# Moving the attention accumulation of the steady-state rows from VectorE to ScalarE and GpSimd

A Trainium2 kernel in raw Bass, reviewed for correctness before it was run.

## The reference

~~~python
import numpy as np
import jax
import jax.numpy as jnp
def _softmax(x, axis=-1):
    return jax.nn.softmax(x, axis=axis)
def _gelu(x):
    return jax.nn.gelu(x, approximate=True)
def _silu(x):
    return jax.nn.silu(x)
def _sigmoid(x):
    return jax.nn.sigmoid(x)
def _layernorm(x, axis=-1, eps=1e-05):
    m = jnp.mean(x, axis=axis, keepdims=True)
    v = jnp.var(x, axis=axis, keepdims=True)
    return (x - m) / jnp.sqrt(v + eps)
def _scatter_add(tgt, idx, src, axis=0):
    return tgt.at[idx].add(src)
def _segment_sum(src, seg, n):
    return jax.ops.segment_sum(src, seg, n)
kernel_name = 'mk_adj_resnorm_d2_adj_r2_a21315'
def setup_inputs(seed: int=0):
    np.random.seed(seed)
    _w = jnp.asarray
    def _rec_inputs():
        import jax
        import jax.numpy as jnp
        _gk = jax.random.key(seed)
        x = -0.000929 + 1 * jax.random.normal(jax.random.fold_in(_gk, 1), (4096, 128), jnp.float32)
        _a = jax.random.bernoulli(jax.random.fold_in(_gk, 2), 0.000976562, (4096, 4096))
        _af = _a.astype(jnp.float32)
        adj = _af
        return (x, adj)
    x, adj = _rec_inputs()
    def _L0_gnn_setup():
        import jax, jax.numpy as jnp
        import numpy as np
        N, D = (4096, 128)
        EDGE_PROB = 0.005
        COS_EPS = 1e-08
        key = jax.random.key(seed)
        kx, ka = jax.random.split(key)
        x = jax.random.normal(kx, (N, D), dtype=jnp.float32)
        adj = (jax.random.uniform(ka, (N, N)) < EDGE_PROB).astype(jnp.float32)
        return {'t': jnp.float32(0.0), 'x': x, 'adj': adj, 'alpha': jnp.float32(0.5), 'beta': jnp.float32(1.0)}
    _L0_gnn_all = _L0_gnn_setup()
    _L0_gnn_in = {k: v for k, v in _L0_gnn_all.items() if k in ('t', 'alpha', 'beta')}
    del _L0_gnn_all
    def _L1_gnn_setup():
        import jax, jax.numpy as jnp
        import numpy as np
        N = 8192
        IN_DIM = 128
        OUT_DIM = 128
        key = jax.random.key(seed)
        k1, k2, k3 = jax.random.split(key, 3)
        X = jax.random.normal(k1, (N, IN_DIM), dtype=jnp.float32)
        adjm = jax.random.uniform(k2, (N, N), dtype=jnp.float32)
        stdv = float(np.sqrt(2.0 / (IN_DIM + OUT_DIM)))
        weights = jax.random.uniform(k3, (IN_DIM, OUT_DIM), dtype=jnp.float32, minval=-stdv, maxval=stdv)
        return {'X': X, 'adjm': adjm, 'weights': weights}
    _L1_gnn_all = _L1_gnn_setup()
    _L1_gnn_in = {k: v for k, v in _L1_gnn_all.items() if k in ('weights',)}
    del _L1_gnn_all
    return {'x': x, 'adj': adj, 'L0_gnn_t': _L0_gnn_in['t'], 'L0_gnn_alpha': _L0_gnn_in['alpha'], 'L0_gnn_beta': _L0_gnn_in['beta'], 'L1_gnn_weights': _L1_gnn_in['weights']}
def reference(x, adj, L0_gnn_t, L0_gnn_alpha, L0_gnn_beta, L1_gnn_weights):
    import jax
    import jax.numpy as jnp
    def _L0_gnn_ref(t, x, adj, alpha, beta):
        import jax, jax.numpy as jnp
        import numpy as np
        N, D = (4096, 128)
        EDGE_PROB = 0.005
        COS_EPS = 1e-08
        deg = jnp.clip(adj.sum(axis=1), 1.0)
        dis = deg ** (-0.5)
        adj_norm = dis[:, None] * adj * dis[None, :]
        diffusion = adj_norm @ x - x
        norms = jnp.maximum(jnp.linalg.norm(x, axis=-1), COS_EPS)
        sim = x @ x.T / (norms[:, None] * norms[None, :])
        attn = jax.nn.softmax(beta * sim * adj, axis=1)
        attn = jax.lax.stop_gradient(attn)
        return diffusion + jax.nn.sigmoid(alpha) * (attn @ x - x)
    def _L1_gnn_ref(X, adjm, weights):
        import jax, jax.numpy as jnp
        import numpy as np
        N = 8192
        IN_DIM = 128
        OUT_DIM = 128
        XW = jnp.matmul(X, weights)
        Y = jnp.matmul(adjm, XW)
        return jax.nn.relu(Y)
    x = _layernorm(x + _L0_gnn_ref(L0_gnn_t, x, adj, L0_gnn_alpha, L0_gnn_beta), axis=-1)
    x = _layernorm(x + _L1_gnn_ref(x, adj, L1_gnn_weights), axis=-1)
    return x
_drawn_inputs = setup_inputs
def setup_inputs(seed=0):
    import zlib
    import numpy as np
    out = dict(_drawn_inputs(seed))
    spreads = {}
    factors = {}
    for name, (base, spread) in spreads.items():
        noise = np.random.default_rng([zlib.crc32(name.encode()), seed]).standard_normal(out[name].shape)
        drawn = base * np.exp(spread * noise) if base else spread * noise
        out[name] = jnp.asarray(drawn.astype(out[name].dtype))
    for name, factor in factors.items():
        out[name] = (out[name] * factor).astype(out[name].dtype)
    return out
~~~

## The kernel before

This version passed the check below.

Parts that the change does not touch are left out, as marked.

~~~python
from contextlib import ExitStack
import concourse.bass as bass
from concourse import mybir
ALU = mybir.AluOpType
ACT = mybir.ActivationFunctionType
AX = mybir.AxisListType
F32 = mybir.dt.float32
F16 = mybir.dt.float16
F8 = mybir.dt.float8e4
U8 = mybir.dt.uint8
U32 = mybir.dt.uint32
I32 = mybir.dt.int32
P = 128
K = 4
BANK = 512
BYTE_ONE = 64
BYTE_F8 = 2.0
XN_SCALE = 64.0
E_SCALE = 4096.0
X_SCALE = 4096.0
W_SCALE = 128.0
LN_EPS = 1e-5
MIN_NORM = 1e-8
LOWEST = -3.0e38
def two_layer_gnn(nc, x, adj, alpha, beta, weights, out):
    N, D = x.shape
    R = N // P
    B = R // K
    CH = 1024
    C = N // CH
    TC = CH // P
    H = N // BANK
    TH = BANK // P
    LAG = 3
    TB = 4
    EXP_ORDER = (2, 3, 0, 1)
    ATTEND_ORDER = (0, 4, 1, 5, 2, 6, 3, 7)
    X_ORDER = (0, 2, 1, 3)
    LAST_EXP = (0, 2, 3, 1)
    G = 4
    assert D == P and C == 4 and H == 8 and R == 32 and B == 8
    with ExitStack() as ctx:
        def sb(name, shape, dt):
            return ctx.enter_context(nc.sbuf_tensor(name, shape, dt))
        def psum(name, shape, dt):
            return ctx.enter_context(nc.psum_tensor(name, shape, dt))
        def sem(name):
            return ctx.enter_context(nc.semaphore(name))
        packT = sb("packT", [P, R, CH // K], U32)
        stage = sb("stage", [P, G, N // K], U32)
        land = sb("land", [P, C, CH], F32)
        x_keep = sb("x_keep", [P, R, D], F32)
        adj_bytes = sb("adj_bytes", [P, 2, N], U8)
        x_parts = sb("x_parts", [P, R, 2 * D], F16)
        xn_parts = sb("xn_parts", [P, 2, N], F16)
        xn_signed = sb("xn_signed", [P, 2, 2, P], F16)
        y_parts = sb("y_parts", [P, R, 2, D], F16)
        scores = sb("scores", [P, 2, N], F32)
        u = sb("u", [P, R, D], F32)
        eT_parts = sb("eT_parts", [P, TB, 2, BANK], F16)
        e_parts = sb("e_parts", [P, 2, 2, CH], F16)
        eTx = sb("eTx", [P, 2, 2, 2 * TC, P], F16)
        ident = sb("ident", [P, P], F32)
        col = sb("col", [P, 30], F32)
        packed = sb("packed", [P, 2, CH // K], U32)
        norm = sb("norm", [P, R], F32)
        norm_r = sb("norm_r", [P, R], F32)
        deg = sb("deg", [P, C, R], F32)
        deg_unit = sb("deg_unit", [P, C], F32)
        dis = sb("dis", [P, R], F32)
        dis_out = sb("dis_out", [P, R], F32)
        cmax = sb("cmax", [P, 2, H], F32)
        csum = sb("csum", [P, 2, C], F32)
        stats = sb("stats", [P, 6], F32)
        mv = sb("mv", [P, 2, 2], F32)
        def c(n):
            return col[:, n:n + 1]
        alpha_c, beta_c, e_alpha, sigma, _, abs_beta = (c(n) for n in range(6))
        neg_max = [c(6), c(29)]
        total, r_total, gain = (c(n) for n in range(7, 10))
        attn_scale, x_up, dif_scale, w_up, w_down, eps_c = (c(n) for n in range(10, 16))
        great = col[:, 16:18]
        pow2 = col[:, 18:20]
        rpow2 = col[:, 20:22]
        std = col[:, 22:24]
        sign_beta, top = c(24), c(25)
        table_loads = [c(26), c(27), c(28)]
        rstd = sb("rstd", [P, 2], F32)
        ps_s = psum("ps_s", [P, 2, BANK], F32)
        ps_e = psum("ps_e", [P, 4, BANK], F32)
# ... lines 91 to 108 left out
        xnt_lo = sem("xnt_lo")
        sign_done = sem("sign_done")
        signed = sem("signed")
        top_done = sem("top_done")
# ... lines 113 to 120 left out
        x_hi = sem("x_hi")
        x_lo = sem("x_lo")
        u_init = sem("u_init")
        cast_done = sem("cast_done")
        pack_step = sem("pack_step")
        packed_done = sem("packed_done")
        adj_turned = sem("adj_turned")
        adj_stored = sem("adj_stored")
        s_done = sem("s_done")
        scores_done = sem("scores_done")
        max_done = sem("max_done")
        exp_done = sem("exp_done")
        e_turned = sem("e_turned")
        e_hi = sem("e_hi")
        e_lo = sem("e_lo")
        ex_hi = sem("ex_hi")
        ex_lo = sem("ex_lo")
        ex_turned = [sem(f"ex_turned{n}") for n in range(2)]
        attn_part = sem("attn_part")
        u_half = sem("u_half")
        attn_read = sem("attn_read")
        total_done = sem("total_done")
        deg_step = sem("deg_step")
        deg_done = sem("deg_done")
        deg_root = sem("deg_root")
        dis_done = sem("dis_done")
        y_done = sem("y_done")
        y_hi = sem("y_hi")
        y_lo = sem("y_lo")
        staged = sem("staged")
        rows_done = sem("rows_done")
        sums_read = sem("sums_read")
        hi_added = sem("hi_added")
        bn_done = sem("bn_done")
        var_done = sem("var_done")
        std_done = sem("std_done")
        rstd_done = sem("rstd_done")
        x1_done = sem("x1_done")
        x1_turned = sem("x1_turned")
        x1_kept = sem("x1_kept")
        out_done = sem("out_done")
        x1t_done = sem("x1t_done")
        xw_done = sem("xw_done")
# ... lines 164 to 178 left out
        xw_ps = [ps_acc, ps_at]
        attn_ps = [ps_acc[:, :], ps_e[:, 3, :]]
        sum_ps = [ps_s[:, 0, :], ps_s[:, 1, :], ps_e[:, 2, :], ps_e[:, 3, :]]
        wts_early = eT_parts[:, 0, 0, 0:2 * P].bitcast(F32)
# ... lines 183 to 192 left out
        def _(sp):
# ... lines 194 to 198 left out
            def turn_ex(r, q, n):
                sp.wait_ge(ex_lo, 2 * r + (n + 1))
                sp.dma_start_transpose(eTx[:, q, n, :, :],
                                       e_parts[:, n, :, :].rearrange("p a j -> p (a j)")).wait_op(
                                           x_loaded[0], 16, "sem-ge").then_inc(ex_turned[n], 16)
            for i in range(C):
                land_piece(0, 0, i)
# ... lines 206 to 239 left out
        def _(pool):
            nc.gpsimd.memset(ones2, 1.0)
            nc.gpsimd.memset(ident[:, :], 0.0).then_inc(ident_zero, 1)
            pool.wait_ge(ident_zero, 1)
            nc.gpsimd.affine_select(out=ident[:, :], in_=ident[:, :], compare_op=ALU.not_equal, fill=1.0, base=0,
                                    pattern=[[-1, P]], channel_multiplier=1).then_inc(ident_done, 1)
            def unit_rows(q):
                pool.wait_ge(rnorm_done, q + 1)
                nc.gpsimd.tensor_tensor(
                    early[:, q * CH:(q + 1) * CH].rearrange("p (r d) -> p r d", d=D), x_keep[:, q * TC:(q + 1) * TC, :],
                    norm_r[:, q * TC:(q + 1) * TC].unsqueeze(2).to_broadcast([P, TC, D]),
                    ALU.mult).then_inc(xn_done[q], 1)
            def sign_block(r, q, first=False):
                if not first:
                    pool.wait_ge(s_done, r * H - H)
                nc.gpsimd.tensor_tensor(xn_signed[:, q, :, :], xn_parts[:, :, bass.ds(r * P, P)],
                                        sign_beta.unsqueeze(2).to_broadcast([P, 2, P]), ALU.mult).then_inc(signed, 1)
            def pack(r, q, first=False):
                pool.wait_ge(cast_done, r * C + C)
                if not first:
                    pool.wait_ge(adj_turned, r - 1)
                nc.gpsimd.tensor_tensor(packed[:, q, :], words[q][:, 0, :], words[q][:, 1, :],
                                        ALU.add).then_inc(pack_step, 1)
                pool.wait_ge(pack_step, 2 * r + 1)
                nc.gpsimd.tensor_tensor(packed[:, q, :], packed[:, q, :], words[q][:, 2, :],
                                        ALU.add).then_inc(pack_step, 1)
                pool.wait_ge(pack_step, 2 * r + 2)
                nc.gpsimd.tensor_tensor(packed[:, q, :], packed[:, q, :], words[q][:, 3, :],
                                        ALU.add).then_inc(packed_done, 1)
            def ex_high(r, q, n, first=False, place=0):
                pool.wait_ge(exp_done, r * C + (n + 1 + place))
                if not first:
                    pool.wait_ge(ex_turned[n], r * 16)
                nc.gpsimd.tensor_scalar(e_parts[:, n, 0, :], scores[:, q, (n + 2) * CH:(n + 3) * CH], E_SCALE, 1.0,
                                        ALU.mult, ALU.mult).wait_op(sign_done, 1, "sem-ge").then_inc(ex_hi, 1)
            def x_scale(n):
                q = X_ORDER[n]
                nc.gpsimd.tensor_scalar(u[:, q * TC:(q + 1) * TC, :], x_keep[:, q * TC:(q + 1) * TC, :], x_up, 1.0,
                                        ALU.mult, ALU.mult).then_inc(x_scaled, 1)
            def x_split(n):
                q = X_ORDER[n]
                x_scale(n)
                nc.gpsimd.tensor_scalar(x_parts[:, q * TC:(q + 1) * TC, 0:D], x_keep[:, q * TC:(q + 1) * TC, :], x_up, 1.0,
                                        ALU.mult, ALU.mult).then_inc(x_hi, 1)
                pool.wait_ge(x_scaled, n + 1)
                pool.wait_ge(x_hi, n + 1)
                nc.gpsimd.tensor_tensor(x_parts[:, q * TC:(q + 1) * TC, D:2 * D], u[:, q * TC:(q + 1) * TC, :],
                                        x_parts[:, q * TC:(q + 1) * TC, 0:D], ALU.subtract).then_inc(x_lo, 1)
            def minus_x(q):
                pool.wait_ge(x_lo, C)
                nc.gpsimd.tensor_scalar(u[:, q * TC:(q + 1) * TC, :], x_keep[:, q * TC:(q + 1) * TC, :], sigma, -1.0,
                                        ALU.mult, ALU.mult).then_inc(u_init, 1)
            for i in range(C):
                nc.gpsimd.memset(deg_unit[:, i:i + 1], float(1 << i) / BYTE_ONE).then_inc(deg_step, 1)
            unit_rows(1)
            unit_rows(2)
            pool.wait_ge(sign_done, 1)
            pool.wait_ge(xnt_lo, 1)
            sign_block(0, 0, first=True)
            sign_block(1, 1, first=True)
            pool.wait_ge(scales_done, 1)
            x_split(0)
            x_split(1)
            pack(0, 0, first=True)
            ex_high(0, 0, 0, first=True)
            ex_high(0, 0, 1, first=True)
            sign_block(2, 0)
            x_split(2)
            x_split(3)
            ex_high(1, 1, 0)
            pack(1, 1, first=True)
            ex_high(1, 1, 1)
            sign_block(3, 1)
            pool.wait_ge(sigma_done, 1)
            for q in range(C):
                minus_x(q)
            pack(2, 0)
            ex_high(2, 0, 0)
            ex_high(2, 0, 1)
            with pool.Fori(2, R - 5, 2) as r:
                sign_block(r + 2, 0)
                pack(r + 1, 1)
                ex_high(r + 1, 1, 0)
                ex_high(r + 1, 1, 1)
                sign_block(r + 3, 1)
                pack(r + 2, 0)
                ex_high(r + 2, 0, 0)
                ex_high(r + 2, 0, 1)
            sign_block(R - 2, 0)
            pack(R - 3, 1)
            ex_high(R - 3, 1, 0)
            ex_high(R - 3, 1, 1)
            sign_block(R - 1, 1)
            pack(R - 2, 0)
            pool.wait_ge(cast_done, C * R)
            pool.wait_ge(deg_step, C)
            nc.gpsimd.tensor_tensor(deg[:, :, :], deg[:, :, :], deg_unit[:, :].unsqueeze(2).to_broadcast([P, C, R]),
                                    ALU.mult).then_inc(deg_step, 1)
            pool.wait_ge(deg_step, C + 1)
            nc.gpsimd.tensor_tensor(deg[:, 0:2, :], deg[:, 0:2, :], deg[:, 2:4, :], ALU.add).then_inc(deg_step, 1)
            pool.wait_ge(deg_step, C + 2)
            nc.gpsimd.tensor_tensor(dis[:, :], deg[:, 0, :], deg[:, 1, :], ALU.add).then_inc(deg_step, 1)
            pool.wait_ge(deg_step, C + 3)
            nc.gpsimd.tensor_scalar(dis[:, :], dis[:, :], 1.0, 1.0, ALU.mult, ALU.max).then_inc(deg_done, 1)
            ex_high(R - 2, 0, 0)
            ex_high(R - 2, 0, 1)
            pack(R - 1, 1)
            pool.wait_ge(dis_done, 1)
            def y_rows(q):
                y_q = x_keep[:, q * TC:(q + 1) * TC, :]
                nc.gpsimd.tensor_tensor(y_q, y_q, norm_r[:, q * TC:(q + 1) * TC].unsqueeze(2).to_broadcast([P, TC, D]),
                                        ALU.mult).then_inc(y_done, 1)
            y_rows(0)
            y_rows(1)
            y_rows(2)
            ex_high(R - 1, 1, 0, place=1)
# ... lines 356 to 358 left out
        def _(act):
            def squares(q):
                act.wait_ge(x_loaded[q], 16)
                nc.scalar.activation(early[:, q * CH:(q + 1) * CH],
                                     x_keep[:, q * TC:(q + 1) * TC, :].rearrange("p r d -> p (r d)"),
                                     ACT.Square).then_inc(squares_done, 1)
            def block_squares(q):
                act.wait_ge(x_loaded[q], 16)
                for r in range(q * TC, (q + 1) * TC):
                    ins = nc.scalar.activation(early[:, r * P:(r + 1) * P], x_keep[:, r, :], ACT.Square,
                                               accum_out=norm[:, r:r + 1])
                ins.then_inc(squares_done, 1)
            def norm_root(q):
                act.wait_ge(norms2_done, q + 1)
                nc.scalar.activation(norm[:, q * TC:(q + 1) * TC], norm[:, q * TC:(q + 1) * TC], ACT.Sqrt,
                                     scale=1.0 / (XN_SCALE * XN_SCALE)).then_inc(root_done, 1)
            def cast(r, q, i, first=False):
                if not first:
                    act.wait_ge(packed_done, r - 1)
                act.wait_ge(land_full[i], r * 16 + 16)
                nc.scalar.activation(adj_bytes[:, q, i * CH:(i + 1) * CH], land[:, i, :], ACT.Copy,
                                     scale=float(BYTE_ONE >> i), accum_out=deg[:, i, bass.ds(r, 1)]).then_inc(cast_done, 1)
            act.dma_start(alpha_c, alpha.rearrange("(a o) -> a o", o=1).to_broadcast([P, 1])).then_inc(small_loaded, 16)
            act.dma_start(beta_c, beta.rearrange("(a o) -> a o", o=1).to_broadcast([P, 1])).then_inc(small_loaded, 16)
            act.dma_start(wts_early, weights).then_inc(w_loaded, 16)
            act.wait_ge(eps_set, 1)
            nc.scalar.activation(table_loads[0], eps_c, ACT.Sqrt)
            def turned_high(g):
                act.wait_ge(xnt_turned, g + 1)
                nc.scalar.activation(xn_parts[:, 0, g * BANK:(g + 1) * BANK], ps_e[:, g % 4, :],
                                     ACT.Copy).then_inc(xnt_hi, 1)
            def unit_half(q, a):
                if a == 0:
                    act.wait_ge(rnorm_done, q + 1)
                for r in range(q * TC + a * TC // 2, q * TC + (a + 1) * TC // 2):
                    ins = nc.scalar.activation(early[:, r * P:(r + 1) * P], x_keep[:, r, :], ACT.Copy,
                                               scale=norm_r[:, r:r + 1])
                ins.then_inc(xn_done[q], 1)
            squares(0)
# ... lines 398 to 409 left out
            turned_high(3)
            cast(0, 0, 0, first=True)
            turned_high(4)
            turned_high(5)
            cast(0, 0, 1, first=True)
            turned_high(6)
            turned_high(7)
            act.wait_ge(small_loaded, 32)
            nc.scalar.activation(e_alpha, alpha_c, ACT.Exp, scale=-1.0).then_inc(alpha_exp, 1)
            cast(0, 0, 2, first=True)
            cast(0, 0, 3, first=True)
            cast(1, 1, 0, first=True)
            cast(1, 1, 1, first=True)
            def exps(r, q, i, order=EXP_ORDER):
                if i == order[0]:
                    act.wait_ge(max_done, r + 1)
                piece = scores[:, q, i * CH:(i + 1) * CH]
                nc.scalar.activation(piece, piece, ACT.Exp, bias=neg_max[q], scale=abs_beta,
                                     accum_out=csum[:, q, i:i + 1]).then_inc(exp_done, 1)
            def e_high(r, b, start=False):
                act.wait_ge(e_turned, r * TB + (b + 1))
                if not start:
                    act.wait_ge(attn_part, r * H + (ATTEND_ORDER.index(b) + 1 - H))
                nc.scalar.activation(eT_parts[:, b, 0, :], ps_e[:, b % 2, :], ACT.Copy,
                                     scale=E_SCALE).then_inc(e_hi, 1)
            def row(r, q, start=False):
                for h in range(H):
                    if h % 2 == 0:
                        e_high(r, h // 2, start)
                    if h < C:
                        cast(r + 2, q, h)
                    else:
                        exps(r + 1, 1 - q, EXP_ORDER[h - C])
            exps(0, 0, 2)
            exps(0, 0, 3)
            exps(0, 0, 0)
            cast(1, 1, 2, first=True)
            exps(0, 0, 1)
            cast(1, 1, 3, first=True)
            row(0, 0, start=True)
            row(1, 1)
            with act.Fori(2, R - 3, 2) as r:
                row(r, 0)
                row(r + 1, 1)
            def y_high(q):
                act.wait_ge(y_done, q + 1)
                nc.scalar.activation(y_parts[:, q * TC:(q + 1) * TC, 0, :], x_keep[:, q * TC:(q + 1) * TC, :],
                                     ACT.Copy).then_inc(y_hi, 1)
            e_high(R - 2, 0)
            act.wait_ge(deg_done, 1)
            nc.scalar.activation(dis[:, :], dis[:, :], ACT.Sqrt).then_inc(deg_root, 1)
            nc.scalar.activation(table_loads[1], eps_c, ACT.Exp)
            e_high(R - 2, 1)
            y_high(0)
            e_high(R - 2, 2)
            exps(R - 1, 1, 0, LAST_EXP)
            exps(R - 1, 1, 2, LAST_EXP)
            e_high(R - 2, 3)
            exps(R - 1, 1, 3, LAST_EXP)
            e_high(R - 1, 0)
            exps(R - 1, 1, 1, LAST_EXP)
            e_high(R - 1, 1)
# ... lines 472 to 477 left out
            def root(r, q, base):
                act.wait_ge(var_done, r + (base + 1))
                nc.scalar.activation(std[:, q:q + 1], var[q], ACT.Sqrt, bias=eps_c).then_inc(std_done, 1)
            def turned_out(r, n):
                act.wait_ge(x1_done, r + 1)
                nc.scalar.activation(u[:, r, :], x1_now[:, n, :], ACT.Copy).then_inc(x1_kept, 1)
                act.wait_ge(x1_turned, r + 1)
                nc.scalar.activation(x1t[:, n % 2, :], ps_s[:, n % 2, 0:P], ACT.Copy).then_inc(x1t_done, 1)
            def xw_high(r, n):
                act.wait_ge(xw_done, r + 1)
                nc.scalar.activation(x_parts[:, r, 0:D], xw_ps[n % 2][:, 0:P], ACT.Copy,
                                     scale=w_up).then_inc(xw_hi, 1)
            def step(r, n, lag):
                if lag >= 5:
# ... lines 492 to 504 left out
            def sum_high(r, n):
                act.wait_ge(rows_done, r + (R + 1))
                nc.scalar.activation(summed[:, n % 2, :], ps_e[:, n, 0:D], ACT.Copy, scale=w_down).then_inc(hi_scaled, 1)
            sum_high(0, 0)
            for r in range(1, G):
# ... lines 510 to 517 left out
        def _(dve):
# ... lines 519 to 525 left out
            def norms2(q):
# ... lines 527 to 531 left out
                nc.vector.tensor_scalar(norm[:, q * TC:(q + 1) * TC], norm[:, q * TC:(q + 1) * TC],
                                        MIN_NORM * MIN_NORM, None, ALU.max).then_inc(norms2_done, 1)
            def rnorm(q):
                dve.wait_ge(root_done, q + 1)
# ... lines 536 to 548 left out
            link(nc.vector.tensor_scalar(sign_beta, sign_beta, -1.0, None, ALU.add))
            nc.vector.tensor_scalar(abs_beta, beta_c, sign_beta, None, ALU.mult).then_inc(sign_done, 1)
            norms2(0)
            norms2(1)
# ... lines 553 to 573 left out
            link(nc.vector.reciprocal(rpow2, pow2))
            nc.vector.tensor_scalar(x_up, rpow2[:, 0:1], X_SCALE / XN_SCALE, None, ALU.mult).then_inc(scales_done, 1)
            for g in range(4, H):
                xnt_low(g)
            def store_adj(r):
                dve.wait_ge(adj_turned, r + 1)
                nc.vector.tensor_copy(packT[:, r, :], ps_at[:, 0:CH // K].bitcast(U32)).then_inc(adj_stored, 1)
            def mask(r, q, h, start=False):
                dve.wait_ge(s_done, r * H + (h + 1))
                if not start and h < TB:
# ... lines 584 to 588 left out
                nc.vector.tensor_tensor_reduce(
# ... lines 590 to 592 left out
                    1.0 / (XN_SCALE * XN_SCALE * (BYTE_ONE >> (h // 2))), LOWEST, ALU.mult, ALU.max, cmax[:, q, h:h + 1]
                ).wait_op(sign_done, 1, "sem-ge").then_inc(scores_done, 1)
            def row_max(r, q):
                dve.wait_ge(scores_done, r * H + H)
                nc.vector.tensor_reduce(top, cmax[:, q, :], AX.X, ALU.max, negate=True).then_inc(top_done, 1)
                dve.wait_ge(top_done, r + 1)
                nc.vector.tensor_scalar(neg_max[q], top, abs_beta, None, ALU.mult).then_inc(max_done, 1)
            def e_low(r, b):
                dve.wait_ge(e_hi, r * TB + (b + 1))
                nc.vector.scalar_tensor_tensor(eT_parts[:, b, 1, :], ps_e[:, b % 2, :], E_SCALE,
                                               eT_parts[:, b, 0, :], ALU.mult, ALU.subtract).then_inc(e_lo, 1)
            def ex_low(r, q, n):
                dve.wait_ge(ex_hi, 2 * r + (n + 1))
                nc.vector.scalar_tensor_tensor(e_parts[:, n, 1, :], scores[:, q, (n + 2) * CH:(n + 3) * CH], E_SCALE,
                                               e_parts[:, n, 0, :], ALU.mult, ALU.subtract).then_inc(ex_lo, 1)
            def attn_add(r, q):
                dve.wait_ge(attn_part, r * H + H)
                dve.wait_ge(total_done, 3 * r + 3)
                nc.vector.scalar_tensor_tensor(u[:, r, :], attn_ps[q][:, 0:D], gain, u[:, r, :],
                                               ALU.mult, ALU.add).then_inc(u_half, 1)
                dve.wait_ge(u_half, r + 1)
                nc.vector.scalar_tensor_tensor(u[:, r, :], attn_ps[q][:, D:2 * D], gain, u[:, r, :],
                                               ALU.mult, ALU.add).then_inc(attn_read, 1)
            def total_step(r, q, n, start=False):
                if n == 0:
                    dve.wait_ge(exp_done, r * C + C)
                    ins = nc.vector.tensor_reduce(total, csum[:, q, :], AX.X, ALU.add)
                elif n == 1:
                    dve.wait_ge(total_done, 3 * r + 1)
                    ins = nc.vector.reciprocal(r_total, total)
                else:
                    dve.wait_ge(total_done, 3 * r + 2)
                    if not start:
                        dve.wait_ge(attn_read, r)
                    ins = nc.vector.tensor_scalar(gain, r_total, attn_scale, None, ALU.mult)
                ins.then_inc(total_done, 1)
            for h in range(H):
                mask(0, 0, h, start=True)
            row_max(0, 0)
            dve.wait_ge(alpha_exp, 1)
            link(nc.vector.tensor_scalar(sigma, e_alpha, 1.0, None, ALU.add))
            nc.vector.reciprocal(sigma, sigma).then_inc(sigma_done, 1)
            dve.wait_ge(sigma_done, 1)
            link(nc.vector.tensor_scalar(w_up, rpow2[:, 1:2], W_SCALE, None, ALU.mult))
            link(nc.vector.tensor_scalar(w_down, pow2[:, 1:2], 1.0 / (W_SCALE * BYTE_F8), None, ALU.mult))
            link(nc.vector.tensor_scalar(dif_scale, pow2[:, 0:1], XN_SCALE / (X_SCALE * BYTE_F8), None, ALU.mult))
            link(nc.vector.tensor_scalar(attn_scale, pow2[:, 0:1], sigma, XN_SCALE / (X_SCALE * E_SCALE),
                                         ALU.mult, ALU.mult))
            for h in range(C - 1):
                mask(1, 1, h, start=True)
            ex_low(0, 0, 0)
            mask(1, 1, C - 1, start=True)
            def stage_block(r, n, pieces=range(C)):
                for i in pieces:
                    nc.vector.tensor_scalar(stage[:, bass.ds(n, 1), i * CH // K:(i + 1) * CH // K], packT[:, bass.ds(r, 1), :], i,
                                            BYTE_ONE * 0x01010101, ALU.logical_shift_left,
                                            ALU.bitwise_and).then_inc(staged, 1)
            def degrees():
                dve.wait_ge(deg_root, 1)
                link(nc.vector.reciprocal(dis[:, :], dis[:, :]))
                nc.vector.tensor_scalar(norm_r[:, :], dis[:, :], x_up, None, ALU.mult).then_inc(dis_done, 1)
                nc.vector.tensor_scalar(dis_out[:, :], dis[:, :], dif_scale, None, ALU.mult).then_inc(dis_done, 1)
            def y_low(q):
                dve.wait_ge(y_hi, q + 1)
                nc.vector.tensor_tensor(y_parts[:, q * TC:(q + 1) * TC, 1, :], x_keep[:, q * TC:(q + 1) * TC, :],
                                        y_parts[:, q * TC:(q + 1) * TC, 0, :], ALU.subtract).then_inc(y_lo, 1)
            def row(r, q, start=False, second=False, spread=None):
                for h in range(H):
                    if h < C:
                        mask(r + 1, 1 - q, h + C, start)
                    else:
                        mask(r + 2, q, h - C)
                    if h % 2 == 0:
                        e_low(r, h // 2)
                    if h == 1:
                        ex_low(r, q, 1)
                    if h == 3:
                        row_max(r + 1, 1 - q)
                    if h == 3 and spread:
                        stage_block(spread[0], spread[0], (spread[1],))
                    if h == 5 and not start:
                        if second:
                            dve.wait_ge(u_init, C)
                        attn_add(r - 1, 1 - q)
                    if h == 6:
                        store_adj(r)
                    if h == 7:
                        ex_low(r + 1, 1 - q, 0)
                    if h in (3, 4, 6):
                        total_step(r, q, (3, 4, 6).index(h), start)
            row(0, 0, start=True)
            row(1, 1, second=True)
            with dve.Fori(2, R - 15, 2) as r:
                row(r, 0)
                row(r + 1, 1)
            for n in range(C * (G - 1)):
                row(R - 14 + n, n % 2, spread=(n // C, n % C))
            mask(R - 1, 1, 4)
            degrees()
            e_low(R - 2, 0)
            mask(R - 1, 1, 5)
            ex_low(R - 2, 0, 1)
            mask(R - 1, 1, 6)
            mask(R - 1, 1, 7)
            row_max(R - 1, 1)
            e_low(R - 2, 1)
            total_step(R - 2, 0, 0)
            total_step(R - 2, 0, 1)
            attn_add(R - 3, 1)
            total_step(R - 2, 0, 2)
            store_adj(R - 2)
            e_low(R - 2, 2)
            y_low(0)
            e_low(R - 2, 3)
            dve.wait_ge(adj_stored, R - 1)
            ex_low(R - 1, 1, 0)
            e_low(R - 1, 0)
            ex_low(R - 1, 1, 1)
            e_low(R - 1, 1)
            y_low(1)
            attn_add(R - 2, 0)
            store_adj(R - 1)
            e_low(R - 1, 2)
            y_low(2)
            e_low(R - 1, 3)
            y_low(3)
            for n in range(3):
                total_step(R - 1, 1, n)
            stage_block(3, 3)
            attn_add(R - 1, 1)
            dve.wait_ge(dis_done, 2)
            dve.wait_ge(adj_stored, R)
            def spread(r, q, base):
                dve.wait_ge(relu_done if base else sums_read, r + 1)
                nc.vector.bn_stats(stats[:, :], u[:, r, :]).wait_op(sign_done, 1, "sem-ge").then_inc(bn_done, 1)
                dve.wait_ge(bn_done, r + (base + 1))
                nc.vector.bn_aggr(mv[:, q, :], stats[:, :]).wait_op(sign_done, 1, "sem-ge").then_inc(var_done, 1)
            def head0(r, n, first=False):
                ps = sum_ps[n] if first else ps_e[:, n, :]
                nc.vector.scalar_tensor_tensor(u[:, r, :], ps[:, 0:D], dis_out[:, bass.ds(r, 1)], u[:, r, :],
                                               ALU.mult, ALU.add).then_inc(hi_added, 1)
                dve.wait_ge(hi_added, r + 1)
                nc.vector.scalar_tensor_tensor(u[:, r, :], ps[:, D:2 * D], dis_out[:, bass.ds(r, 1)], u[:, r, :],
                                               ALU.mult, ALU.add).then_inc(sums_read, 1)
                spread(r, n % 2, 0)
            def head1(r, n):
                dve.wait_ge(hi_scaled, r + 1)
                nc.vector.scalar_tensor_tensor(summed[:, n % 2, :], ps_e[:, n, D:2 * D], w_down, summed[:, n % 2, :],
                                               ALU.mult, ALU.add).then_inc(sums_read, 1)
                dve.wait_ge(sums_read, r + (R + 1))
                nc.vector.scalar_tensor_tensor(u[:, r, :], summed[:, n % 2, :], 0.0, u[:, r, :],
                                               ALU.max, ALU.add).then_inc(relu_done, 1)
                spread(r, n % 2, R)
            def normalise(r, n, base, wait=True):
                q = n % 2
                dve.wait_ge(std_done, r + (base + 1))
                nc.vector.reciprocal(rstd[:, q:q + 1], std[:, q:q + 1]).then_inc(rstd_done, 1)
                dve.wait_ge(rstd_done, r + (base + 1))
                if base == 0 and wait:
                    dve.wait_ge(x1_turned, r - 3)
                    dve.wait_ge(x1_kept, r - 3)
# ... lines 754 to 795 left out
        def _(pe):
# ... lines 797 to 801 left out
            def turn_rows(g):
# ... lines 803 to 809 left out
                ins.then_inc(xnt_turned, 1)
            def turn_adj(r, q, first=False):
                if first:
                    pe.wait_ge(scales_done, 1)
# ... lines 814 to 819 left out
                ins.then_inc(adj_turned, 1)
            def cosines(r, q, h, start=False):
                if start:
                    pe.wait_ge(xnt_lo, max(h + 1, 6) if h >= 2 else h + 1)
# ... lines 824 to 833 left out
                ins.then_inc(s_done, 1)
            def turn_e(r, q, b, start=False, order=EXP_ORDER):
                if b % 2 == 0:
                    pe.wait_ge(exp_done, r * C + (order.index(b // 2) + 1))
# ... lines 838 to 843 left out
                ins.then_inc(e_turned, 1)
            def attend(r, q, k, start=False, early=False, order=ATTEND_ORDER):
                b = order[k]
                if b < TB:
# ... lines 848 to 850 left out
                if k == 0 and not early:
                    pe.wait_ge(attn_read, r - 1)
                if start:
                    pe.wait_ge(x_lo, X_ORDER.index(b // 2) + 1)
                for n in range(TH):
# ... lines 856 to 863 left out
                    ins = nc.tensor.matmul(attn_ps[q][:, 0:D], lo, x_parts[:, t, 0:D],
                                           start=False, stop=(k == H - 1 and n == TH - 1), skip_group_check=True)
                ins.then_inc(attn_part, 1)
            y_tiles = [y_parts[:, t, :, :] for t in range(R)]
            xw_tiles = [x_parts[:, t, :] for t in range(R)]
            def sums(r, i):
# ... lines 870 to 876 left out
                if i == C - 1:
                    ins.then_inc(rows_done, 1)
            def row(r, q, start=False, second=False):
                for h in range(H):
                    if h % 2 == 0:
# ... lines 882 to 958 left out
            def whole_row(r, n, y, layer):
                pe.wait_ge(staged, r * C + (layer * R * C + C))
                pe.wait_ge(sums_read, r + (layer * R + 1 - G))
                for t in range(R):
                    ins = add_tile(n, stage8[n], t, y)
                    if t == 0:
                        ins.wait_op(ident_done, 1, "sem-ge")
                    if layer == 0 and t == R // 2:
                        turn_x1(r - G, n)
# ... lines 968 to 970 left out
            for i in range(C):
                sums(2, i)
            pe.wait_ge(attn_read, R)
            for i in range(C):
                sums(3, i)
# ... lines 976 to 1005 left out
_INS = ["x", "adj", "L0_gnn_alpha", "L0_gnn_beta", "L1_gnn_weights"]
def kernel(**inputs):
# ... lines 1008 to 1013 left out
    for name in _INS:
        a = _np.ascontiguousarray(inputs[name])
        arrays[f"in_{name}"] = a
        args.append(nc.dram_tensor(f"in_{name}", a.shape, _mybir.dt.from_np(a.dtype), kind="ExternalInput").ap())
    res = nc.dram_tensor("out_0", (4096, 128), _mybir.dt.float32, kind="ExternalOutput").ap()
# ... lines 1019 to 1022 left out
~~~

## The change

The change takes work off VectorE in the attention loop of layer 0. For rows 0 to R-4, ScalarE evacuates the attention product from PSUM into a new SBUF tile `attn_sb`, applying the softmax gain on the way, and GpSimd adds the high and low halves into `u`. New semaphores `attn_half` and `attn_added` order the two GpSimd adds and the reuse of `attn_sb`. The last three rows keep the fused VectorE path, and VectorE waits for all the GpSimd adds before it goes on to layer 0's output.

~~~diff
--- before.py
+++ after.py
@@ -61,8 +61,9 @@
         e_parts = sb("e_parts", [P, 2, 2, CH], F16)
         eTx = sb("eTx", [P, 2, 2, 2 * TC, P], F16)
         ident = sb("ident", [P, P], F32)
         col = sb("col", [P, 30], F32)
+        attn_sb = sb("attn_sb", [P, 2 * D], F32)
         packed = sb("packed", [P, 2, CH // K], U32)
         norm = sb("norm", [P, R], F32)
         norm_r = sb("norm_r", [P, R], F32)
         deg = sb("deg", [P, C, R], F32)
@@ -138,8 +139,10 @@
         ex_turned = [sem(f"ex_turned{n}") for n in range(2)]
         attn_part = sem("attn_part")
         u_half = sem("u_half")
         attn_read = sem("attn_read")
+        attn_half = sem("attn_half")
+        attn_added = sem("attn_added")
         total_done = sem("total_done")
         deg_step = sem("deg_step")
         deg_done = sem("deg_done")
         deg_root = sem("deg_root")
@@ -284,8 +287,15 @@
                 pool.wait_ge(x_scaled, n + 1)
                 pool.wait_ge(x_hi, n + 1)
                 nc.gpsimd.tensor_tensor(x_parts[:, q * TC:(q + 1) * TC, D:2 * D], u[:, q * TC:(q + 1) * TC, :],
                                         x_parts[:, q * TC:(q + 1) * TC, 0:D], ALU.subtract).then_inc(x_lo, 1)
+            def attn_add(r):
+                pool.wait_ge(attn_read, r + 1)
+                nc.gpsimd.tensor_tensor(u[:, bass.ds(r, 1), :], u[:, bass.ds(r, 1), :], attn_sb[:, 0:D].unsqueeze(1),
+                                        ALU.add).wait_op(sign_done, 1, "sem-ge").then_inc(attn_half, 1)
+                pool.wait_ge(attn_half, r + 1)
+                nc.gpsimd.tensor_tensor(u[:, bass.ds(r, 1), :], u[:, bass.ds(r, 1), :], attn_sb[:, D:2 * D].unsqueeze(1),
+                                        ALU.add).wait_op(sign_done, 1, "sem-ge").then_inc(attn_added, 1)
             def minus_x(q):
                 pool.wait_ge(x_lo, C)
                 nc.gpsimd.tensor_scalar(u[:, q * TC:(q + 1) * TC, :], x_keep[:, q * TC:(q + 1) * TC, :], sigma, -1.0,
                                         ALU.mult, ALU.mult).then_inc(u_init, 1)
@@ -315,23 +325,29 @@
                 minus_x(q)
             pack(2, 0)
             ex_high(2, 0, 0)
             ex_high(2, 0, 1)
+            pool.wait_ge(u_init, C)
+            attn_add(0)
             with pool.Fori(2, R - 5, 2) as r:
                 sign_block(r + 2, 0)
                 pack(r + 1, 1)
                 ex_high(r + 1, 1, 0)
                 ex_high(r + 1, 1, 1)
+                attn_add(r - 1)
                 sign_block(r + 3, 1)
                 pack(r + 2, 0)
                 ex_high(r + 2, 0, 0)
                 ex_high(r + 2, 0, 1)
+                attn_add(r)
             sign_block(R - 2, 0)
             pack(R - 3, 1)
             ex_high(R - 3, 1, 0)
             ex_high(R - 3, 1, 1)
+            attn_add(R - 5)
             sign_block(R - 1, 1)
             pack(R - 2, 0)
+            attn_add(R - 4)
             pool.wait_ge(cast_done, C * R)
             pool.wait_ge(deg_step, C)
             nc.gpsimd.tensor_tensor(deg[:, :, :], deg[:, :, :], deg_unit[:, :].unsqueeze(2).to_broadcast([P, C, R]),
                                     ALU.mult).then_inc(deg_step, 1)
@@ -431,10 +447,19 @@
                 if not start:
                     act.wait_ge(attn_part, r * H + (ATTEND_ORDER.index(b) + 1 - H))
                 nc.scalar.activation(eT_parts[:, b, 0, :], ps_e[:, b % 2, :], ACT.Copy,
                                      scale=E_SCALE).then_inc(e_hi, 1)
-            def row(r, q, start=False):
+            def attn_out(r, q, first=False):
+                act.wait_ge(attn_part, r * H + H)
+                if not first:
+                    act.wait_ge(attn_added, r)
+                act.wait_ge(total_done, 3 * r + 3)
+                nc.scalar.activation(attn_sb[:, :], attn_ps[q][:, 0:2 * D], ACT.Copy,
+                                     scale=gain).then_inc(attn_read, 1)
+            def row(r, q, start=False, second=False):
                 for h in range(H):
+                    if h == 4 and not start:
+                        attn_out(r - 1, 1 - q, second)
                     if h % 2 == 0:
                         e_high(r, h // 2, start)
                     if h < C:
                         cast(r + 2, q, h)
@@ -446,9 +471,9 @@
             cast(1, 1, 2, first=True)
             exps(0, 0, 1)
             cast(1, 1, 3, first=True)
             row(0, 0, start=True)
-            row(1, 1)
+            row(1, 1, second=True)
             with act.Fori(2, R - 3, 2) as r:
                 row(r, 0)
                 row(r + 1, 1)
             def y_high(q):
@@ -655,9 +680,9 @@
             def y_low(q):
                 dve.wait_ge(y_hi, q + 1)
                 nc.vector.tensor_tensor(y_parts[:, q * TC:(q + 1) * TC, 1, :], x_keep[:, q * TC:(q + 1) * TC, :],
                                         y_parts[:, q * TC:(q + 1) * TC, 0, :], ALU.subtract).then_inc(y_lo, 1)
-            def row(r, q, start=False, second=False, spread=None):
+            def row(r, q, start=False, spread=None):
                 for h in range(H):
                     if h < C:
                         mask(r + 1, 1 - q, h + C, start)
                     else:
@@ -669,20 +694,16 @@
                     if h == 3:
                         row_max(r + 1, 1 - q)
                     if h == 3 and spread:
                         stage_block(spread[0], spread[0], (spread[1],))
-                    if h == 5 and not start:
-                        if second:
-                            dve.wait_ge(u_init, C)
-                        attn_add(r - 1, 1 - q)
                     if h == 6:
                         store_adj(r)
                     if h == 7:
                         ex_low(r + 1, 1 - q, 0)
                     if h in (3, 4, 6):
                         total_step(r, q, (3, 4, 6).index(h), start)
             row(0, 0, start=True)
-            row(1, 1, second=True)
+            row(1, 1)
             with dve.Fori(2, R - 15, 2) as r:
                 row(r, 0)
                 row(r + 1, 1)
             for n in range(C * (G - 1)):
@@ -718,8 +739,9 @@
             y_low(3)
             for n in range(3):
                 total_step(R - 1, 1, n)
             stage_block(3, 3)
+            dve.wait_ge(attn_added, R - 3)
             attn_add(R - 1, 1)
             dve.wait_ge(dis_done, 2)
             dve.wait_ge(adj_stored, R)
             def spread(r, q, base):
~~~

## The check

The check is the build for the chip, then a run in the instruction-level simulator with its race detector on. The run must end, and the outputs must be finite and agree with the reference within bounds. The ways it can end:

A. it passes
B. a data race: two accesses to the same memory (SBUF, PSUM or DRAM) that nothing orders, a PSUM bank conflict among them
C. a semaphore race: a wait that different increments can meet, or an increment or clear that is not ordered with a wait and can change what the wait sees
D. deadlock or hang: instructions wait on each other for ever, whether the build finds the cycle, the simulator stops, or the run times out
E. NaN or inf turns up in an output or on the way
F. wrong values: finite, but they differ from the reference by more than the check allows
G. a read of memory that was never written or still holds another tile's data, or an access out of bounds
H. the build refuses the kernel: no space, an operand or instruction that the hardware rules do not allow, or a check of the builder such as low-precision accumulation
I. the chip stops the program with an error

## The review, before the run

**Rows covered.** ScalarE calls `attn_out(r - 1, ...)` in every row but the first. Its rows run from 1 to R-3, since `Fori(2, R - 3, 2)` ends with r = 28 and row 29. That covers 0..28.

GpSimd calls `attn_add(0)`, then r-1 and r for r = 2, 4, ..., 26, which is 1..26, then R-5 = 27 and R-4 = 28. Both engines cover 29 rows. VectorE keeps 29, 30 and 31. No row is lost or doubled.

**`attn_sb`.** ScalarE writes row r after `act.wait_ge(attn_added, r)`. GpSimd reads after `pool.wait_ge(attn_read, r + 1)`. One slot is enough, and the order is closed both ways.

**`gain`.** VectorE rewrites it for row r after `dve.wait_ge(attn_read, r)`. ScalarE reads it after `total_done` reaches 3r+3. Safe.

**`attn_ps`.** TensorE restarts a bank after `pe.wait_ge(attn_read, r - 1)`, and `attn_read` now follows ScalarE's read. The other parity is in another bank. Safe.

**`attn_read` with two producers.** ScalarE supplies 29 increments and VectorE would supply 3. Before its first, VectorE passes `total_step(R - 3, ...)`, which waits for 29. The increments are ordered, and the planned total is R.

**`u`.** GpSimd waits `u_init` before its first add and `attn_half` between the two adds. VectorE's removed `u_init` wait is covered through `ex_hi` and `attn_read`, which follow GpSimd's own wait. The final `dve.wait_ge(attn_added, R - 3)` asks for 29, which GpSimd supplies.

**ScalarE position.** `attn_out(r - 1)` sits before `e_high(r, 2)`, so ScalarE waits there for the whole of row r-1's `attn_part`. VectorE's `e_low(r, 2)` then stalls too. The `e_high(r, 0)` and `e_high(r, 1)` results and the casts of row r+2 are already issued by then. A cycle looks unlikely, but the order of TensorE's `row` is not shown.

**Space and operands.** `attn_sb` adds 1 KiB per partition. The visible tensors come to about 222 KiB with it, under the 224 KiB that the Trainium skill's SBUF page gives as active. It is tight, but the previous version already exceeded the 208 KiB figure and built. GpSimd touches only SBUF.

**`u_half`, the least trusted place.** VectorE's own `attn_add(r, q)` is untouched by the diff. It still does `.then_inc(u_half, 1)` on the first add and then `dve.wait_ge(u_half, r + 1)`.

That absolute count was right when VectorE ran rows 0..31, because row r's first add was increment r+1. The only visible increment of `u_half` is in this function. An increment in hidden code would have broken the old one-to-one count.

Now the first call on VectorE is `attn_add(R - 3, 1)`, with r = 29. Its first add raises `u_half` from 0 to 1, and the next line waits for 30. The 29 earlier increments went with the removed row calls. GpSimd's replacement counts on `attn_half`, not `u_half`. Even all three remaining calls would bring it only to 3.

VectorE therefore stops for good in the tail. `attn_read` stays at 29, so `total_step(R - 2, 0, 2)` and `e_low(R - 2, 2)` are never reached. TensorE's `pe.wait_ge(attn_read, R)` cannot pass, and no output row is written. The wait should have been rebased by R-3, or the counter advanced for the moved rows.

Nothing found before that point gives a race, and the numerics change only in rounding.

Chances: A 2%, B 3%, C 1%, D 90%, E 0%, F 1%, G 0%, H 3%, I 0%.

Forecast: D

## The result

The version deadlocked.

~~~text
DeadlockException: Deadlock detected!
simulate(): machine quiescent with 22 timeline(s) still parked — deadlock:
  core 0 I-2403: parked on SemWait { wait: SyncWait { sync_type: semaphore, id: 157, ant_name: Some("u_half"), wait_mode: sem_ge_imm, wait_value: Some(30), wait_reg: None }, receive_overhead_ns: 7 }
  core 0 I-2405: parked on DeviceAcquire { device: Engine { engine: DVE, component: WAIT_STAGE }, role: OTHER, parts: DeviceParts { mask: 65535, mode: 0 } }
  core 0 I-283: parked on SemWait { wait: SyncWait { sync_type: semaphore, id: 153, ant_name: Some("ex_lo"), wait_mode: sem_ge_imm, wait_value: Some(63), wait_reg: None }, receive_overhead_ns: 0 }
  core 0 I-4029: parked on DeviceAcquire { device: Engine { engine: PE, component: WAIT_STAGE }, role: OTHER, parts: DeviceParts { mask: 65535, mode: 0 } }
  core 0 I-4029: parked on SemWait { wait: SyncWait { sync_type: semaphore, id: 151, ant_name: Some("e_lo"), wait_mode: sem_ge_imm, wait_value: Some(123), wait_reg: None }, receive_overhead_ns: 29 }
  core 0 I-4030: parked on DeviceAcquire { device: Engine { engine: PE, component: WAIT_STAGE }, role: OTHER, parts: DeviceParts { mask: 65535, mode: 0 } }
  core 0 I-4031: parked on DeviceAcquire { device: Engine { engine: PE, component: WAIT_STAGE }, role: OTHER, parts: DeviceParts { mask: 65535, mode: 0 } }
  core 0 I-4032: parked on DeviceAcquire { device: Engine { engine: PE, component: WAIT_STAGE }, role: OTHER, parts: DeviceParts { mask: 65535, mode: 0 } }
  core 0 I-4033: parked on DeviceAcquire { device: Engine { engine: PE, component: WAIT_STAGE }, role: OTHER, parts: DeviceParts { mask: 65535, mode: 0 } }
  core 0 I-4034: parked on DeviceAcquire { device: Engine { engine: PE, component: WAIT_STAGE }, role: OTHER, parts: DeviceParts { mask: 65535, mode: 0 } }
  core 0 I-4035: parked on DeviceAcquire { device: Engine { engine: PE, component: WAIT_STAGE }, role: OTHER, parts: DeviceParts { mask: 65535, mode: 0 } }
  core 0 I-4036: parked on DeviceAcquire { device: Engine { engine: PE, component: WAIT_STAGE }, role: OTHER, parts: DeviceParts { mask: 65535, mode: 0 } }
  core 0 I-4868: parked on SemWait { wait: SyncWait { sync_type: semaphore, id: 96, ant_name: Some("barrier_Pool_Activation_PE_DVE_SP_gather"), wait_mode: sem_ge_imm, wait_value: Some(4), wait_reg: None }, receive_overhead_ns: 8 }
  core 0 I-938: parked on SemWait { wait: SyncWait { sync_type: semaphore, id: 149, ant_name: Some("e_turned"), wait_mode: sem_ge_imm, wait_value: Some(125), wait_reg: None }, receive_overhead_ns: 4 }
  Core 0: DVE waits for an instruction of its own.
[cut]
~~~

## The repair

A later version passed the same check. Against the failing version:

~~~diff
--- before.py
+++ after.py
@@ -629,19 +629,19 @@
             def ex_low(r, q, n):
                 dve.wait_ge(ex_hi, 2 * r + (n + 1))
                 nc.vector.scalar_tensor_tensor(e_parts[:, n, 1, :], scores[:, q, (n + 2) * CH:(n + 3) * CH], E_SCALE,
                                                e_parts[:, n, 0, :], ALU.mult, ALU.subtract).then_inc(ex_lo, 1)
             def attn_add(r, q):
                 dve.wait_ge(attn_part, r * H + H)
                 dve.wait_ge(total_done, 3 * r + 3)
                 nc.vector.scalar_tensor_tensor(u[:, r, :], attn_ps[q][:, 0:D], gain, u[:, r, :],
                                                ALU.mult, ALU.add).then_inc(u_half, 1)
-                dve.wait_ge(u_half, r + 1)
+                dve.wait_ge(u_half, r + 4 - R)
                 nc.vector.scalar_tensor_tensor(u[:, r, :], attn_ps[q][:, D:2 * D], gain, u[:, r, :],
                                                ALU.mult, ALU.add).then_inc(attn_read, 1)
             def total_step(r, q, n, start=False):
                 if n == 0:
                     dve.wait_ge(exp_done, r * C + C)
                     ins = nc.vector.tensor_reduce(total, csum[:, q, :], AX.X, ALU.add)
                 elif n == 1:
                     dve.wait_ge(total_done, 3 * r + 1)
                     ins = nc.vector.reciprocal(r_total, total)
~~~

## Why

The fault is an absolute wait count left behind when the work it counted moved to other engines. VectorE's `attn_add(r, q)` raises `u_half` by one with its first add, `.then_inc(u_half, 1)`. It then waits `dve.wait_ge(u_half, r + 1)` before the second add reads `u` back. That count holds only if VectorE runs every row from 0, so that row r's first add is increment r+1.

The change removed the call `attn_add(r - 1, 1 - q)` from VectorE's `row`. Rows 0 to 28 went to ScalarE's `attn_out` and GpSimd's `attn_add(r)`. Those raise `attn_read`, `attn_half` and `attn_added`, and never `u_half`. VectorE keeps three calls, all in its tail: `attn_add(R - 3, 1)`, `attn_add(R - 2, 0)` and `attn_add(R - 1, 1)`, which are rows 29, 30 and 31.

For row 29 the first add takes `u_half` from 0 to 1, and the wait then asks for 29 + 1 = 30. The tool shows exactly this: `u_half` with `wait_value: Some(30)`. In code order, the only increments still to come are in the two later calls on the same engine, behind the wait. They would bring the count only to 3. The tool's line `DVE waits for an instruction of its own.` fits.

The other parked waits follow from VectorE's tail order.

- `e_lo` at 123 is 30·4 + 3, so it needs `e_low(R - 2, 2)`. VectorE's code has that after `attn_add(R - 3, 1)`. TensorE is the engine queued behind this wait.
- `ex_lo` at 63 is 2·31 + 1, so it needs `ex_low(R - 1, 1, 0)`, also later in the tail. This is the form of SP's wait in `turn_ex`, `sp.wait_ge(ex_lo, 2 * r + (n + 1))`, for r = 31 and n = 0.
- `e_turned` at 125 is 31·4 + 1, the wait in ScalarE's `e_high(R - 1, 0)`. TensorE raises `e_turned`, and TensorE is parked on `e_lo`.

So these engines wait for VectorE, directly or through TensorE, and VectorE waits on itself. The barrier wait fits an engine that has reached the end, though the message does not name which.

The repair changes one line: `dve.wait_ge(u_half, r + 1)` becomes `dve.wait_ge(u_half, r + 4 - R)`. With R = 32 this is r - 28, which gives 1, 2 and 3 for rows 29, 30 and 31. Each value is reached exactly when that row's own first add completes. The order between the two adds is therefore kept, and the repair cures the fault. Deleting the wait (not run) would also end the deadlock. It would leave the second add reading `u` with no wait to order it after the first, and the Trainium skill's page "VectorE: DVE Perf Modes" says the pipeline drain does not make a same-engine read-after-write safe.

The repair touches nothing else. `attn_out`, GpSimd's adds, the new semaphores, `attn_sb` and `dve.wait_ge(attn_added, R - 3)` stand as they were in the version that passed.

The message does not print the value `u_half` had reached. The figure 1 comes from counting the visible code, and part of the code is left out.

## On a chip

Yes, by the code: the three `attn_add` calls left on VectorE can never bring `u_half` to 30, so VectorE would stop there and the execute would not end. The Trainium skill's page "Debugging Trainium Hangs" lists unsatisfiable semaphore waits among the causes of kernel-level hangs; no chip run is shown.

## The review in hindsight

The review was right in letter and in cause. The deciding step was to check a function that the diff leaves unchanged against its new set of callers: "Its first add raises `u_half` from 0 to 1, and the next line waits for 30." It also counted the calls that remain, so it could say that even all three would reach only 3. It named the rebase by R-3, which is exactly the repair's `r + 4 - R`.

Its account of what follows was right as well: `e_low(R - 2, 2)` is never reached, and the tool shows `e_lo` stuck below 123. It added that TensorE's `pe.wait_ge(attn_read, R)` cannot pass. In the run TensorE stopped earlier, at that `e_lo` wait, so the later wait was not what held it. This does not affect the verdict.

## What to carry to other kernels

When some trips of a job move to another engine, list every semaphore that the old code raised on those trips and re-count every wait on it, including waits in functions the diff does not touch. A wait written as a function of the row number assumes that every earlier row it counts still raises that semaphore. Where only the last rows remain, subtract the increments that left with the other rows and that no other engine now makes, and keep the wait, because it orders the second access after the first.
